# Moving the expert down-projection out of the MLP phase into the attention phases, splitting the first chunk's score loop over two phases, and re-placing the side tasks

A Trainium2 kernel in raw Bass, reviewed for correctness before it was run.

## The reference

~~~python
import numpy as np
import jax
import jax.numpy as jnp
def _softmax(x, axis=-1):
    return jax.nn.softmax(x, axis=axis)
def _gelu(x):
    return jax.nn.gelu(x, approximate=True)
def _silu(x):
    return jax.nn.silu(x)
def _sigmoid(x):
    return jax.nn.sigmoid(x)
def _layernorm(x, axis=-1, eps=1e-05):
    m = jnp.mean(x, axis=axis, keepdims=True)
    v = jnp.var(x, axis=axis, keepdims=True)
    return (x - m) / jnp.sqrt(v + eps)
def _scatter_add(tgt, idx, src, axis=0):
    return tgt.at[idx].add(src)
def _segment_sum(src, seg, n):
    return jax.ops.segment_sum(src, seg, n)
kernel_name = 'mk_prb_d1_jaxref_r8_21286a'
def setup_inputs(seed: int=0):
    np.random.seed(seed)
    _w = jnp.asarray
    def _L0_attn_setup():
        import jax, jax.numpy as jnp
        import numpy as np
        import math
        N_HEAD = 16
        N_EMBD = 128
        HEAD_DIM = N_EMBD // N_HEAD
        ROPE_BASE = 10000.0
        def _rope_cos_sin(T, dh, dtype):
            inv_freq = 1.0 / ROPE_BASE ** (jnp.arange(0, dh, 2, dtype=jnp.float32) / dh)
            freqs = jnp.arange(T, dtype=jnp.float32)[:, None] * inv_freq[None, :]
            cos = jnp.repeat(jnp.cos(freqs), 2, axis=-1).astype(dtype)
            sin = jnp.repeat(jnp.sin(freqs), 2, axis=-1).astype(dtype)
            return (cos, sin)
        def _apply_rope(x, cos, sin):
            x_even = x[..., ::2]
            x_odd = x[..., 1::2]
            x_rot = jnp.stack((-x_odd, x_even), axis=-1).reshape(x.shape)
            return x * cos + x_rot * sin
        key = jax.random.key(seed)
        k1, k2, k3 = jax.random.split(key, 3)
        B, T, C = (2, 256, N_EMBD)
        x = jax.random.normal(k1, (B, T, C), dtype=jnp.float32)
        Wqkv = jax.random.normal(k2, (C, 3 * C), dtype=jnp.float32) * (1.0 / math.sqrt(C))
        Wproj = jax.random.normal(k3, (C, C), dtype=jnp.float32) * (1.0 / math.sqrt(C))
        return {'x': x, 'Wqkv': Wqkv, 'Wproj': Wproj}
    _L0_attn_in = _L0_attn_setup()
    def _L0_ffn_setup():
        import jax, jax.numpy as jnp
        import numpy as np
        B, T, D = (2, 256, 128)
        DCD = 512
        RET = 128
        NEXP = 512
        NKEYS = 64
        H = 4
        KPH = 8
        key = jax.random.key(seed)
        ks = jax.random.split(key, 10)
        s = lambda k, shape, scale: jax.random.normal(k, shape, jnp.float32) * scale
        return {'hidden_states': jax.random.normal(ks[0], (B, T, D), jnp.float32), 'Wg': s(ks[1], (D, DCD), 0.02), 'bg': jnp.zeros((DCD,), jnp.float32), 'Wu': s(ks[2], (D, DCD), 0.02), 'bu': jnp.zeros((DCD,), jnp.float32), 'Wd': s(ks[3], (DCD, D), 0.02), 'bd': jnp.zeros((D,), jnp.float32), 'Wq': s(ks[4], (D, RET * H), 0.02), 'keys': s(ks[5], (H, NKEYS, 2, RET // 2), 0.02), 'down_embed': s(ks[6], (NEXP, D), 0.02), 'up_embed': s(ks[7], (NEXP, D), 0.02)}
    _L0_ffn_in = _L0_ffn_setup()
    _d = {'L0_attn_x': _L0_attn_in['x'], 'L0_attn_Wqkv': _L0_attn_in['Wqkv'], 'L0_attn_Wproj': _L0_attn_in['Wproj'], 'L0_ffn_Wg': _L0_ffn_in['Wg'], 'L0_ffn_bg': _L0_ffn_in['bg'], 'L0_ffn_Wu': _L0_ffn_in['Wu'], 'L0_ffn_bu': _L0_ffn_in['bu'], 'L0_ffn_Wd': _L0_ffn_in['Wd'], 'L0_ffn_bd': _L0_ffn_in['bd'], 'L0_ffn_Wq': _L0_ffn_in['Wq'], 'L0_ffn_keys': _L0_ffn_in['keys'], 'L0_ffn_down_embed': _L0_ffn_in['down_embed'], 'L0_ffn_up_embed': _L0_ffn_in['up_embed']}
    _x0 = _d['L0_attn_x']
    _d['L0_attn_x'] = jax.random.normal(jax.random.fold_in(jax.random.key(seed), 1), (4, 1024, 128), dtype=_x0.dtype)
    del _x0
    return _d
def reference(L0_attn_x, L0_attn_Wqkv, L0_attn_Wproj, L0_ffn_Wg, L0_ffn_bg, L0_ffn_Wu, L0_ffn_bu, L0_ffn_Wd, L0_ffn_bd, L0_ffn_Wq, L0_ffn_keys, L0_ffn_down_embed, L0_ffn_up_embed):
    def _L0_attn_ref(x, Wqkv, Wproj):
        import jax, jax.numpy as jnp
        import numpy as np
        import math
        N_HEAD = 16
        N_EMBD = 128
        HEAD_DIM = N_EMBD // N_HEAD
        ROPE_BASE = 10000.0
        def _rope_cos_sin(T, dh, dtype):
            inv_freq = 1.0 / ROPE_BASE ** (jnp.arange(0, dh, 2, dtype=jnp.float32) / dh)
            freqs = jnp.arange(T, dtype=jnp.float32)[:, None] * inv_freq[None, :]
            cos = jnp.repeat(jnp.cos(freqs), 2, axis=-1).astype(dtype)
            sin = jnp.repeat(jnp.sin(freqs), 2, axis=-1).astype(dtype)
            return (cos, sin)
        def _apply_rope(x, cos, sin):
            x_even = x[..., ::2]
            x_odd = x[..., 1::2]
            x_rot = jnp.stack((-x_odd, x_even), axis=-1).reshape(x.shape)
            return x * cos + x_rot * sin
        B, T, C = x.shape
        H, Dh = (N_HEAD, HEAD_DIM)
        qkv = x @ Wqkv
        q, k, v = jnp.split(qkv, 3, axis=-1)
        Q = q.reshape(B, T, H, Dh).transpose(0, 2, 1, 3)
        K = k.reshape(B, T, H, Dh).transpose(0, 2, 1, 3)
        V = v.reshape(B, T, H, Dh).transpose(0, 2, 1, 3)
        cos, sin = _rope_cos_sin(T, Dh, x.dtype)
        Q = _apply_rope(Q, cos, sin)
        K = _apply_rope(K, cos, sin)
        scores = jnp.einsum('bhqd,bhkd->bhqk', Q, K) / math.sqrt(Dh)
        causal = jnp.tril(jnp.ones((T, T), dtype=bool))
        scores = jnp.where(causal, scores, jnp.finfo(scores.dtype).min)
        attn = jax.nn.softmax(scores, axis=-1)
        y = jnp.einsum('bhqk,bhkd->bhqd', attn, V)
        y = y.transpose(0, 2, 1, 3).reshape(B, T, C)
        return y @ Wproj
    def _L0_ffn_ref(hidden_states, Wg, bg, Wu, bu, Wd, bd, Wq, keys, down_embed, up_embed):
        import jax, jax.numpy as jnp
        import numpy as np
        B, T, D = (2, 256, 128)
        DCD = 512
        RET = 128
        NEXP = 512
        NKEYS = 64
        H = 4
        KPH = 8
        b, t, d = hidden_states.shape
        q = (hidden_states @ Wq).reshape(b, t, 2, H, RET // 2)
        sim = jnp.einsum('btphn,hkpn->pbthk', q, keys)
        sc, ix = jax.lax.top_k(sim, KPH)
        sx, sy = (sc[0], sc[1])
        ixx, ixy = (ix[0], ix[1])
        all_sc = (sx[..., :, None] + sy[..., None, :]).reshape(b, t, H, KPH * KPH)
        all_ix = (ixx[..., :, None] * NKEYS + ixy[..., None, :]).reshape(b, t, H, KPH * KPH)
        scores, pk = jax.lax.top_k(all_sc, KPH)
        idx = jnp.take_along_axis(all_ix, pk, axis=-1)
        de = down_embed[idx]
        ue = up_embed[idx]
        w = jnp.einsum('btd,bthkd->bthk', hidden_states, de)
        w = jax.nn.silu(w) * jax.nn.softmax(scores, axis=-1)
        experts_states = jnp.einsum('bthk,bthkd->btd', w, ue)
        mlp = jax.nn.silu(hidden_states @ Wg + bg) * (hidden_states @ Wu + bu) @ Wd + bd
        return mlp + experts_states
    x = L0_attn_x
    xn = _layernorm(x, axis=-1)
    x = x + _L0_attn_ref(xn, L0_attn_Wqkv, L0_attn_Wproj) + _L0_ffn_ref(xn, L0_ffn_Wg, L0_ffn_bg, L0_ffn_Wu, L0_ffn_bu, L0_ffn_Wd, L0_ffn_bd, L0_ffn_Wq, L0_ffn_keys, L0_ffn_down_embed, L0_ffn_up_embed)
    return x
_drawn_inputs = setup_inputs
def setup_inputs(seed=0):
    import zlib
    import numpy as np
    out = dict(_drawn_inputs(seed))
    spreads = {'L0_ffn_bg': (0.0, 0.8), 'L0_ffn_bu': (0.0, 0.8), 'L0_ffn_bd': (0.0, 0.1)}
    factors = {'L0_ffn_Wg': 4.415,
     'L0_ffn_Wu': 4.352,
     'L0_ffn_Wd': 3.952,
     'L0_ffn_Wq': 8.0,
     'L0_ffn_keys': 8.0,
     'L0_ffn_down_embed': 7.042,
     'L0_ffn_up_embed': 7.631}
    for name, (base, spread) in spreads.items():
        noise = np.random.default_rng([zlib.crc32(name.encode()), seed]).standard_normal(out[name].shape)
        drawn = base * np.exp(spread * noise) if base else spread * noise
        out[name] = jnp.asarray(drawn.astype(out[name].dtype))
    for name, factor in factors.items():
        out[name] = (out[name] * factor).astype(out[name].dtype)
    return out
~~~

## The kernel before

This version passed the check below.

Parts that the change does not touch are left out, as marked.

~~~python
import numpy as np
import concourse.bass as bass
from concourse import mybir
from contextlib import ExitStack
F32 = mybir.dt.float32
BF16 = mybir.dt.bfloat16
ALU = mybir.AluOpType
ACT = mybir.ActivationFunctionType
AX = mybir.AxisListType
START = 1
B, T, D = 4, 1024, 128
H, DH = 16, 8
F = 512
NEXP, NKEYS, RH, KPH = 512, 64, 4, 8
HALF = D // 2
P = 128
NT = T // P
CHUNK = 512
NC = T // CHUNK
TPC = CHUNK // P
NF = F // P
PAIRS = H // 2
GROUPS = H // 4
XI = NEXP // NKEYS
TERMS = [(0, 0), (0, 1), (1, 0), (0, 2), (1, 1), (2, 0)]
KQ = len(TERMS) * DH
ROWS = P // 2
SCALE = float(DH) ** -0.5
MASKED = -1.0e30
EPS = 1e-5
NCAND = 20
def max_units(c):
    units = []
    for i in range(c * TPC, (c + 1) * TPC):
        for k0 in range(0, P * (i + 1), CHUNK):
            w = min(CHUNK, P * (i + 1) - k0)
            n = max(1, CHUNK // w)
            units += [(i, k0, w, list(range(h + e, h + 2 * n, 2))) for h in range(0, H, 2 * n) for e in range(2)]
    return units
def exp_units(c):
    n = 1 + c
    groups = [(g, kt) for g in range(GROUPS) for kt in range((c + 1) * TPC)]
    return [(c * PRODUCTS[0] + k, g, kt, list(range(4 * g + j, 4 * g + j + n)), max(0, kt - c * TPC) * P)
            for k, (g, kt) in enumerate(groups) for j in range(0, 4, n)]
PRODUCTS = [GROUPS * (c + 1) * TPC for c in range(NC)]
def next_tasks():
    tasks = [("xT", c) for c in range(NC)]
    for n in range(NT + 1):
        if n < NT:
            tasks.append(("qkv", n))
        if n >= 1:
            tasks.append(("parts", n - 1))
    return tasks + mlp_tasks()
def mlp_tasks():
    tasks = [(kind, c, f) for c in range(NC) for kind in ("down", "gate") for f in range(NF)]
    return tasks + [("up", c, f) for c in range(NC) for f in range(NF)]
NEXT = {t: k for k, t in enumerate(next_tasks())}
NNEXT = len(NEXT)
NMLP = len(mlp_tasks())
READER = {t: "scalar" if t[0] in ("down", "gate") else "vector" for t in NEXT}
NREAD = {e: sum(r == e for r in READER.values()) for e in ("scalar", "vector")}
RETRIEVAL = [("sim", 0), ("top", 1.5), ("cand", 2.5), ("best", 3.5), ("dif", 4.3), ("weights", 5),
             ("zsum", 6.2), ("zinv", 7), ("keep", 9), ("inside", 14), ("clip", 15)]
STAGES = [kind for kind, _ in RETRIEVAL]
def reads(t):
    return sum(READER[u] == READER[t] for u in NEXT if NEXT[u] <= NEXT[t])
EARLY = 14
PHASES = [("B", len(max_units(0)), 0.7), ("E", EARLY, 0.7), ("C", len(exp_units(0)), 1.2), ("G", 8, 1.0),
          ("D", len(exp_units(1)), 1.25), ("M", NMLP, 1.0)]
def build_slots():
    slots = {}
    line, now, begin = [], 0.0, {}
    for phase, steps, length in PHASES:
        begin[phase] = now
        for k in range(steps):
            line.append((now, phase, k))
            now += length
    total = now
    def put(phase, step, *tasks):
        slots.setdefault((phase, step), []).extend(tasks)
    def put_at(time, *tasks):
        time %= total
        _, phase, k = next((e for e in line if e[0] >= time), line[0])
        put(phase, k, *tasks)
    for n, (phase, start, slack) in enumerate(RETRIEVE_AT):
        for kind, after in RETRIEVAL:
            at = begin[phase] + start + (after if after < 8 else after + slack)
            if kind == "keep":
                for h in range(RH):
                    put_at(at + 1.2 * h, (kind, n, h))
            else:
                put_at(at, (kind, n))
    u = [len(exp_units(c)) for c in range(NC)]
    for e in range(NF):
        put_at(begin["C"] + EXPERTS_AT[0] + 2.4 * e, ("experts", 0, e))
        put_at(begin["D"] + EXPERTS_AT[1] + 2.5 * e, ("experts", 1, e))
        for c in range(NC):
            put("B", 1 + 18 * c + 3 * e, ("hidden", c, e))
    for g in range(GROUPS):
        at = (g + 1) * u[0] // GROUPS + 1
        put(*(("C", at) if at < u[0] else ("G", 0)), ("ycopy", 0, g))
        put(*(("C", at + 2) if at < u[0] else ("G", 1)), ("y", 0, g))
        at = (g + 1) * u[1] // GROUPS + 1
        put(*(("D", at) if at < u[1] else ("M", 0)), ("ycopy", 1, g))
        put(*(("D", at + 1) if at < u[1] else ("M", 1)), ("y", 1, g))
    put("G", 3, ("yT", 0))
    for e in range(NF + 1):
        put("D", 2 + e // 2, ("out", 0, e))
        put("M", 4 + e // 2, ("out", 1, e))
    put("D", 7, ("outT", 0))
    put("M", 3, ("yT", 1))
    put("M", 8, ("outT", 1))
    put("G", 0, ("ln",))
    put("G", 3, ("xn", 0), ("xT", 0))
    put("G", 5, ("xn", 1), ("xT", 1))
    for n in range(NT + 1):
        at = 3 + 48 * n // NT
        if n < NT:
            put("D", at, ("qkv", n))
        if n >= 1:
            put("D", at + 1, ("split", n - 1))
            put("D", at + 2, ("parts", n - 1))
    return slots
RETRIEVE_AT = [("M", 15, 0), ("B", 9, 0), ("B", 26, 0), ("C", 2, 0), ("C", 20, 0), ("C", 60, 0), ("D", 6, 4), ("D", 30, 4)]
EXPERTS_AT = (22, 60)
SLOTS = build_slots()
MAXIMA = {("B", k): [k] for k in range(len(max_units(0)))}
MAXIMA.update({("E", k): [len(MAXIMA) + k] for k in range(EARLY)})
_done = len(MAXIMA)
_left = len(max_units(0)) + len(max_units(1)) - _done
MAXIMA.update({("C", k): range(_done + _left * k // len(exp_units(0)), _done + _left * (k + 1) // len(exp_units(0)))
               for k in range(len(exp_units(0)))})
PREPARE = ("ln", "xn", "xT", "qkv", "split", "parts")
def is_next(phase, t):
    return t[0] in PREPARE or phase == "M" and t[0] in STAGES
class Pass:
    def __init__(self, i, j, base=0):
        self.i, self.j = i, j
        self.base = base
        order = []
        for phase, steps, _ in PHASES:
            if phase in "EG" and i is not None:
                order.append(("negmaxT", "EG".index(phase)))
            for k in range(steps):
                order += [t for t in self.side(phase, k) if t[0] in ("sim", "experts", "y", "yT", "outT")
                          or t[0] in ("hidden", "out") and t[2] == (NF - 1 if t[0] == "hidden" else NF)]
        self.work = {t: k for k, t in enumerate(order)}
        filling = [t for phase, steps, _ in PHASES for k in range(steps) for t in self.side(phase, k)
                   if t in self.work or t[0] in ("hidden", "out")]
        for before, t in zip(filling, filling[1:]):
            assert t[0] not in ("hidden", "out") or t[2] == 0 or before == (t[0], t[1], t[2] - 1)
    def side(self, phase, step):
        return [t for t in SLOTS.get((phase, step), [])
                if (self.j if is_next(phase, t) else self.i) is not None and not (self.i is None and phase != "M")]
    def batch(self, phase, t):
        return self.j if is_next(phase, t) else self.i
FIRST = Pass(None, 0)
NFIRST = len(FIRST.work)
NWORK = len(Pass(0, 1).work)
ALONE = [("ln",), ("xn", 0), ("xT", 0), ("xn", 1), ("xT", 1)]
for _n in range(NT + 1):
    if _n < NT:
        ALONE.append(("qkv", _n))
    if _n >= 1:
        ALONE += [("split", _n - 1), ("parts", _n - 1)]
def loop_pass(i):
    return Pass(i, i + 1, NFIRST + i * NWORK)
LAST = Pass(B - 1, None, NFIRST + (B - 1) * NWORK)
class Steps:
    def __init__(self, engine, sem, per_pass):
        self.engine, self.sem, self.per, self.base, self.n, self.first = engine, sem, per_pass, 0, 0, 0
    def begin(self, p):
# ... lines 173 to 175 left out
        self.n = 0
    def mark(self, ins):
        ins.then_inc(self.sem, 1)
        self.n += 1
        return self.n
    def need(self, n):
        self.engine.wait_ge(self.sem, START + self.base + n)
    def end(self, p):
        if p.i is not None:
            assert self.n == (self.per if p.j is not None else self.per - self.first), (self.n, self.per, self.first)
def build(nc, x, wqkv, wproj, wg, bg, wu, bu, wd, bd, wq, keys, down, up, rope, out):
    ctx = ExitStack()
    with ctx:
        def sb(name, shape, dt=F32):
            return ctx.enter_context(nc.sbuf_tensor(name, shape, dt))
        def sem(name):
            return ctx.enter_context(nc.semaphore(name))
        parts_dram = nc.dram_tensor("parts_scratch", (2, 3, P, T), BF16, kind="Internal").ap()
        negmax_dram = nc.dram_tensor("negmax_scratch", (2, 3, PAIRS, T), BF16, kind="Internal").ap()
# ... lines 195 to 214 left out
        NPT = 3
# ... lines 216 to 238 left out
        VW = (H - 1) * (DH + 1) + 32
# ... lines 240 to 261 left out
        ND = RH * (KPH + XI + NKEYS)
# ... lines 263 to 278 left out
        work = ctx.enter_context(nc.psum_tensor("work", [P, CHUNK], F32))
        mbank = ctx.enter_context(nc.psum_tensor("mbank", [P, 2, CHUNK], F32))
        sbank = ctx.enter_context(nc.psum_tensor("sbank", [P, 4, CHUNK], F32))
        ybank = ctx.enter_context(nc.psum_tensor("ybank", [P, CHUNK], F32))
        workb = work[:, :].bitcast(BF16)
        max_banks = [mbank[:, 0, :], mbank[:, 1, :], sbank[:, 2, :], sbank[:, 3, :]]
        NMB = len(max_banks)
# ... lines 286 to 332 left out
        NLOAD = 15
        NCONST = 11
        NSTACK = (len(TERMS) * 2 + 1) * 2
        NU = [len(exp_units(c)) for c in range(NC)]
        NM = [len(max_units(c)) for c in range(NC)]
        UNITS, MUNITS = sum(NU), sum(NM)
        PRODS = sum(PRODUCTS)
        SETUP = [downT[:, t * P:(t + 1) * P] for t in range(NF)]
        for h in range(RH):
            SETUP += [wqT[:, :], keysT[:, :], wsim[:, 0, h, :], wsim[:, 1, h, :]]
        def filled(e, p, t):
            e.wait_ge(work_filled, START + p.base + p.work[t] + 1)
        def copied(e, p, t):
            e.wait_ge(work_copied, START + p.base + p.work[t] + 1)
        def filled_before(e, p, t=None):
            e.wait_ge(work_filled, START + p.base + (p.work[t] + 1 if t else 0))
        def next_ready(e, b, t):
            e.wait_ge(next_filled, START + b * NNEXT + NEXT[t] + 1)
        def score_banks(k, heads):
            n = len(heads)
# ... lines 353 to 356 left out
        def _(sp):
# ... lines 358 to 370 left out
            ]:
                sp.dma_start(dst, src, allow_slow_non_contiguous=True).then_inc(weights_loaded, 16)
            for s in (x_loaded, res_loaded, parts_stored, parts_loaded, negmax_stored, negmax_loaded,
                      out_stored, xnT_moved, v_moved):
                sp.sem_inc(s, START)
            def load_rows(dst, batch, n0, n1, loaded):
                sp.dma_start(dst, batch[:, :, n0:n1, :].rearrange("b p n d -> (b p) n d")).then_inc(loaded, 16)
            def run(p, rows, next_rows, out_rows):
                i, j = p.i, p.j
# ... lines 380 to 382 left out
                if i is not None:
                    sp.wait_ge(work_copied, START + p.base)
                    load_rows(xres[:, :, :], rows, 0, TPC, res_loaded)
                    for c in range(NC):
                        cols = slice(c * CHUNK, (c + 1) * CHUNK)
                        copied(sp, p, ("negmaxT", c))
                        sp.dma_start(negmax_dram.rearrange("h s j t -> (h s j) t")[:, cols], negmaxT[:, :])\
                            .then_inc(negmax_stored, 16)
                        sp.wait_ge(negmax_stored, START + (i * NC + c + 1) * 16)
                        for hh in range(2):
                            r = HALF * hh + KQ
                            sp.dma_start(qs[r:r + 3, :, cols], negmax_dram[hh][:, :, cols])\
                                .then_inc(negmax_loaded, 16)
                    copied(sp, p, ("outT", 0))
                    sp.dma_start(out_rows[:, :, 0:TPC, :].rearrange("b p n d -> (b p) n d"), osb[:, :, :])\
                        .then_inc(out_stored, 16)
                    load_rows(xres[:, :, :], rows, TPC, NT, res_loaded)
                if j is not None:
                    sp.wait_ge(next_read_vector, START + j * NREAD["vector"] + reads(("parts", NT - 1)))
                    for s in range(3):
                        for a in range(2):
                            sp.dma_start(parts_dram[a, s], partsT[:, a, s, :]).then_inc(parts_stored, 16)
                    sp.wait_ge(scores_filled, START + j * UNITS)
                    sp.dma_start(xnT[:, :], xnT_next[:, :]).then_inc(xnT_moved, 16)
                    sp.wait_ge(parts_stored, START + (j + 1) * (6 * 16))
                    for t, pair in enumerate(TERMS):
                        for a, dst in ((0, qs), (1, ks)):
                            for hh in range(2):
                                src = parts_dram[a, pair[a]].rearrange("(j h d) t -> h d j t", h=2, d=DH)[hh]
                                r = HALF * hh + DH * t
                                sp.dma_start(dst[r:r + DH, :, :], src).then_inc(parts_loaded, 16)
                    for hh in range(2):
                        r = HALF * hh + KQ
# ... lines 416 to 425 left out
            run(LAST, x_v[B - 1:B], None, o_v[B - 1:B])
            sp.wait_ge(out_stored, START + B * NC * 16)
        @block.gpsimd
        def _(pool):
# ... lines 430 to 433 left out
            for m in (ident, identb):
                g.affine_select(out=m[:, :], in_=m[:, :], pattern=[[-1, P]], compare_op=ALU.not_equal, fill=1.0,
                                base=0, channel_multiplier=1).then_inc(consts_made, 1)
            g.affine_select(out=mask_qk[:, :], in_=mask_qk[:, :], pattern=[[-1, P]], compare_op=ALU.is_ge,
                            fill=MASKED, base=0, channel_multiplier=1).then_inc(consts_made, 1)
            g.affine_select(out=mask_kq[:, :], in_=mask_kq[:, :], pattern=[[1, P]], compare_op=ALU.is_ge,
                            fill=MASKED, base=0, channel_multiplier=-1).then_inc(consts_made, 1)
            g.memset(half_neg[:, :], -0.5).then_inc(consts_made, 1)
            g.memset(eps[:, :], EPS).then_inc(consts_made, 1)
# ... lines 443 to 504 left out
            def run(p):
                steps.begin(p)
                if p is FIRST:
                    for t in ALONE:
                        task(p, "D", t)
                for phase, count, _ in PHASES:
                    for k in range(count):
                        for t in p.side(phase, k):
                            task(p, phase, t)
                steps.end(p)
# ... lines 515 to 519 left out
        def _(act):
            a = nc.scalar
            for n, dst in enumerate(SETUP):
                act.wait_ge(setup_filled, n + 1)
                a.activation(dst, work[:, 0:dst.shape[-1]], ACT.Copy).then_inc(setup_copied, 1)
            act.wait_ge(weights_loaded, 16 * NLOAD)
            act.wait_ge(consts_made, NCONST)
            for s in (yT4_ready, edif_ready, probs_ready, next_read_scalar, work_copied):
                act.sem_inc(s, START)
            def task(p, phase, t):
                kind, b = t[0], p.batch(phase, t)
                if kind in ("negmaxT", "sim", "yT") or kind == "hidden" and t in p.work:
                    filled(act, p, t)
                if kind == "negmaxT":
                    act.wait_ge(negmax_stored, START + (b * NC + t[1]) * 16)
                    a.activation(negmaxT[:, :], workb[0:3 * H, 0:CHUNK], ACT.Copy).then_inc(work_copied, 1)
                elif kind == "sim":
                    n = t[1]
                    act.wait_ge(dif_ready, START + b * NT + n)
                    act.wait_ge(pairs_ready, START + (b * NT + n) * RH)
                    a.activation(sim[:, :, :], work[:, :].rearrange("p (g k) -> p g k", k=NKEYS), ACT.Copy)\
                        .then_inc(work_copied, 1)
                elif kind == "weights":
                    n = t[1]
                    act.wait_ge(dif_ready, START + b * NT + n + 1)
                    act.wait_ge(weighed, START + (b * NT + n) * RH)
                    a.activation(edif[:, :], dif[:, :], ACT.Exp).then_inc(edif_ready, 1)
                elif kind == "ycopy":
                    k = t[1] * GROUPS + t[2]
                    act.wait_ge(probs_used, START + b * PRODS + sum(PRODUCTS[:t[1]])
                                + (t[2] + 1) * PRODUCTS[t[1]] // GROUPS)
                    filled_before(act, p, ("y", (k - 1) // GROUPS, (k - 1) % GROUPS) if k else None)
                    a.activation(yT4[:, :], ybank[:, :], ACT.Copy).then_inc(yT4_ready, 1)
                elif kind == "yT":
                    a.activation(yT[:, :], work[:, :], ACT.Copy).then_inc(work_copied, 1)
                elif kind == "hidden" and t in p.work:
                    filled_before(act, p)
                    a.activation(hidden_sum[:, t[1], :], work[:, :], ACT.Identity, bias=bd_sb[:, 0:1])\
                        .then_inc(work_copied, 1)
            def silu(p, t):
                kind, c, f = t
                if p.i is not None:
                    filled_before(act, p, ("out", c, NF))
                next_ready(act, p.j, t)
                src = mbank[:, next_bank(t), :]
                if kind == "down":
                    a.activation(sexp[:, c, f, :], src, ACT.Silu).then_inc(next_read_scalar, 1)
                else:
                    a.activation(sgate[:, c, f, :], src, ACT.Silu, bias=bg_sb[:, f:f + 1])\
                        .then_inc(next_read_scalar, 1)
            def exponentials(p, c, n):
                prod, gr, kt, heads, q0 = exp_units(c)[n]
                k = sum(NU[:c]) + n
                act.wait_ge(scores_filled, START + p.i * UNITS + k + 1)
                act.wait_ge(probs_used, START + p.i * PRODS + max(prod + 1 - NPT, 0))
                j = heads[0] % 4
                a.activation(pT[:, prod % NPT, j:j + len(heads), q0:CHUNK], score_banks(k, heads)[:, :, q0:CHUNK],
                             ACT.Exp, scale=SCALE).then_inc(probs_ready, 1)
            def run(p):
                for phase, count, _ in PHASES:
                    for k in range(count):
                        if k == 0 and phase in "EG" and p.i is not None:
                            task(p, phase, ("negmaxT", "EG".index(phase)))
                        if phase in "CD" and p.i is not None:
                            exponentials(p, "CD".index(phase), k)
                        if phase == "M" and p.j is not None and READER[mlp_tasks()[k]] == "scalar":
                            silu(p, mlp_tasks()[k])
                        for t in p.side(phase, k):
                            task(p, phase, t)
            run(FIRST)
            with act.Fori(0, B - 1) as i:
                run(loop_pass(i))
            run(LAST)
        @block.vector
        def _(dve):
            v = nc.vector
            TOP_STEPS = 1 + 2 * RH + 4 + 2 + RH + 2
            steps = Steps(dve, dve_steps, NT + 5 * NT + (1 + 3) + (2 + 3) + NT * TOP_STEPS + NC * GROUPS)
            dve.wait_ge(weights_loaded, 16 * NLOAD)
            for s in (stats_done, xn_ready, qk_copied, parts_ready, max_read, negmax_ready, dif_ready,
                      zinv_ready, kept_ready, clipped_ready, next_read_vector, dve_steps):
                dve.sem_inc(s, START)
            def choose(p, phase, t):
                kind, n, b = t[0], t[1], p.batch(phase, t)
                xs, ys = top[:, 0:RH, :], top[:, RH:2 * RH, :]
                def wide(ap, w):
                    return ap.to_broadcast([P, RH, w])
                if kind == "top":
                    copied(dve, p, ("sim", n))
# ... lines 609 to 723 left out
            def task(p, phase, t):
# ... lines 725 to 731 left out
                if kind == "experts":
                    v.tensor_tensor(gT[:, t[1], t[2], :], work[:, :], sexp[:, t[1], t[2], :], ALU.mult)\
                        .then_inc(work_copied, 1)
                elif kind == "y":
                    gr = t[2]
# ... lines 737 to 739 left out
                    v.tensor_tensor(ytm[:, :, 4 * gr:4 * gr + 4, :], wv[:, :, :, 0:DH],
                                    yinv[:, :, :].unsqueeze(3).to_broadcast([P, TPC, 4, DH]), ALU.mult)\
                        .then_inc(work_copied, 1)
                elif kind == "outT":
                    c = t[1]
                    dve.wait_ge(res_loaded, START + 16 * (b * NC + c + 1))
                    dve.wait_ge(out_stored, START + 16 * (b * NC + c))
                    v.tensor_tensor(osb[:, :, :], work[:, :].rearrange("p (n d) -> p n d", d=D), xres[:, :, :],
                                    ALU.add).then_inc(work_copied, 1)
                elif kind == "out" and t in p.work:
                    v.tensor_tensor(oT[:, :], work[:, :], hidden_sum[:, t[1], :], ALU.add).then_inc(work_copied, 1)
            def max_unit(i, k, unit):
                it, k0, w, heads = unit
                dve.wait_ge(max_filled, START + i * MUNITS + k + 1)
# ... lines 754 to 756 left out
            def negated(p, c):
                dve.wait_ge(max_read, START + p.i * MUNITS + sum(NM[:c + 1]))
                n = slice(c * TPC, (c + 1) * TPC)
                m = pmax[:, n, 0, :]
# ... lines 761 to 803 left out
        def _(pe):
            t_ = nc.tensor
            pe.wait_ge(weights_loaded, 16 * NLOAD)
            pe.wait_ge(consts_made, NCONST)
            n = 0
            def setup_done(ins):
                nonlocal n
                ins.then_inc(setup_filled, 1)
                n += 1
                pe.wait_ge(setup_copied, n)
            for t in range(NF):
                setup_done(t_.transpose(work[:, 0:P], down_sb[:, t, :], ident[:, :]))
# ... lines 816 to 821 left out
            for s in (work_filled, max_filled, scores_filled, probs_used, next_filled):
                pe.sem_inc(s, START)
            def tokens(c):
                return slice(c * CHUNK, (c + 1) * CHUNK)
            def task(p, phase, t):
                kind, b = t[0], p.batch(phase, t)
                if kind in ("hidden", "out"):
                    c, e = t[1:]
                    last = NF - 1 if kind == "hidden" else NF
                    if e == 0:
                        pe.wait_ge(work_copied, START + p.base + p.work[kind, c, last])
                    if kind == "hidden":
                        pair = (wd_sb[:, e, :], hT[:, c, e, :])
                    elif e == 0:
                        pair = (wproj_sb[:, :], yT[:, :])
                    else:
                        pair = (up_sb[:, e - 1, :], gT[:, c, e - 1, :])
                    ins = t_.matmul(work[:, :], pair[0], pair[1], start=e == 0, stop=e == last)
                    if e == last:
                        ins.then_inc(work_filled, 1)
                    return
                if t not in p.work:
                    return
                pe.wait_ge(work_copied, START + p.base + p.work[t])
                if kind == "negmaxT":
                    pe.wait_ge(negmax_ready, START + b * NC + t[1] + 1)
                    for n in range(TPC):
                        ins = t_.transpose(workb[:, n * P:(n + 1) * P], negmax_pad[:, n, :], identb[:, :])
                elif kind == "sim":
                    n = t[1]
                    if phase == "M":
                        pe.wait_ge(xnT_moved, START + 16 * (b + 1))
                    ins = t_.matmul(work[:, :], xnT[:, n * P:(n + 1) * P],
                                    wsim[:, :, :, :].rearrange("p a h k -> p (a h k)"), start=True, stop=True)
                elif kind == "y":
                    k = t[1] * GROUPS + t[2]
                    pe.wait_ge(yT4_ready, START + b * NC * GROUPS + k + 1)
                    for n in range(TPC):
                        ins = t_.transpose(work[:, n * P:(n + 1) * P], yT4[:, n * P:(n + 1) * P], ident[:, :])
                elif kind == "yT":
                    for n in range(TPC):
                        ins = t_.transpose(work[:, n * P:(n + 1) * P],
                                           ytm[:, n, :, :].rearrange("p h d -> p (h d)"), ident[:, :])
                elif kind == "experts":
                    pe.wait_ge(coef_ready, START + b * NT + (t[1] + 1) * TPC)
                    for n in range(TPC):
                        ins = t_.transpose(work[:, n * P:(n + 1) * P], coef[:, n, t[2] * P:(t[2] + 1) * P],
                                           ident[:, :])
                elif kind == "outT":
                    for n in range(TPC):
                        ins = t_.transpose(work[:, n * P:(n + 1) * P], oT[:, n * P:(n + 1) * P], ident[:, :])
                ins.then_inc(work_filled, 1)
            def ahead(b, t):
                kind, n, k = t[0], t[-1], NEXT[t]
                bank = mbank[:, k % 2, :]
                if k < 2:
                    pe.wait_ge(max_read, START + b * MUNITS)
                else:
                    before = [u for u in NEXT if NEXT[u] == k - 2][0]
                    if READER[before] == "scalar":
                        pe.wait_ge(next_read_scalar, START + b * NREAD["scalar"] + reads(before))
                    else:
                        pe.wait_ge(next_read_vector, START + b * NREAD["vector"] + reads(before))
                if kind == "xT":
                    pe.wait_ge(xn_ready, START + b * NT + (n + 1) * TPC)
                    for m in range(TPC):
                        ins = t_.transpose(bank[:, m * P:(m + 1) * P], xn[:, n * TPC + m, :], ident[:, :])
                elif kind == "qkv":
                    if n % TPC == 0:
                        pe.wait_ge(next_read_vector, START + b * NREAD["vector"] + reads(("xT", n // TPC)))
                    ins = t_.matmul(bank[:, 0:3 * D], xnT_next[:, n * P:(n + 1) * P], wqkv_sb[:, :],
                                    start=True, stop=True)
                elif kind == "parts":
                    pe.wait_ge(parts_ready, START + b * NT + n + 1)
                    for a in range(2):
                        for s in range(3):
                            m = 3 * a + s
                            ins = t_.transpose(mbankb[k % 2][:, m * P:(m + 1) * P],
                                               parts[:, n % 2, s, a * D:(a + 1) * D], identb[:, :])
                else:
                    w = {"down": downT, "gate": wg_sb, "up": wu_sb}[kind]
                    ins = t_.matmul(bank, w[:, n * P:(n + 1) * P], xnT[:, tokens(t[1])], start=True, stop=True)
                ins.then_inc(next_filled, 1)
            def side(p, phase, k):
                for t in p.side(phase, k):
                    if t in NEXT:
                        ahead(p.j, t)
                    else:
                        task(p, phase, t)
            def max_unit(i, k, unit):
                it, k0, w, heads = unit
                if k >= NMB:
                    pe.wait_ge(max_read, START + i * MUNITS + k - NMB + 1)
                elif k == 0:
                    pe.wait_ge(next_read_vector, START + (i + 1) * NREAD["vector"])
                for s, h in enumerate(heads):
                    r = slice(HALF * (h % 2), HALF * (h % 2) + ROWS)
                    diag = k0 + w == P * (it + 1)
                    ins = t_.matmul(max_banks[k % NMB][:, s * w:(s + 1) * w], qs[r, h // 2, it * P:(it + 1) * P],
                                    ks[r, h // 2, k0:k0 + w], start=True, stop=not diag)
                    if diag:
                        ins = t_.matmul(max_banks[k % NMB][:, (s + 1) * w - P:(s + 1) * w], identb[:, :],
                                        mask_qk[:, :], start=False, stop=True)
                ins.then_inc(max_filled, 1)
            def scores(i, c, k, unit):
                _, gr, kt, heads, q0 = unit
                pe.wait_ge(probs_ready, START + i * UNITS + max(k - 1, sum(NU[:c])))
                banks = score_banks(k, heads)
                for j, h in enumerate(heads):
                    r = slice(HALF * (h % 2), HALF * (h % 2) + ROWS)
                    diag = kt >= c * TPC
                    ins = t_.matmul(banks[:, j, q0:CHUNK], ks[r, h // 2, kt * P:(kt + 1) * P],
                                    qs[r, h // 2, c * CHUNK + q0:(c + 1) * CHUNK], start=True, stop=not diag)
                    if diag:
                        ins = t_.matmul(banks[:, j, q0:q0 + P], identb[:, :], mask_kq[:, :], start=False, stop=True)
                ins.then_inc(scores_filled, 1)
            def values(i, c, m):
                n = NU[c] // PRODUCTS[c]
                prod, gr, kt, _, q0 = exp_units(c)[m * n]
                pe.wait_ge(probs_ready, START + i * UNITS + sum(NU[:c]) + (m + 1) * n)
                if kt == 0:
                    pe.wait_ge(yT4_ready, START + i * NC * GROUPS + c * GROUPS + gr)
                last = kt == (c + 1) * TPC - 1
                for j in range(4):
                    v0 = (4 * gr + j) * (DH + 1)
                    ins = t_.matmul(ybank[32 * j:32 * j + 32, q0:CHUNK], vaug[:, kt, v0:v0 + 32],
                                    pT[:, prod % NPT, j, q0:CHUNK], start=kt == 0, stop=last)
                ins.then_inc(probs_used, 1)
            units = max_units(0) + max_units(1)
            def attention(p, c):
                i = p.i
                pe.wait_ge(negmax_loaded, START + (i * NC + c + 1) * 2 * 16)
                if c == 0:
                    pe.wait_ge(v_moved, START + 16 * (i + 1))
                pairs = exp_units(c)
                base = sum(NU[:c])
                for n, unit in enumerate(pairs):
                    maxima = list(MAXIMA.get(("CD"[c], n), []))
                    for m in maxima[:1]:
                        max_unit(i, m, units[m])
                    scores(i, c, base + n, unit)
                    for m in maxima[1:2]:
                        max_unit(i, m, units[m])
                    done = (n - 1) // (NU[c] // PRODUCTS[c]) - 1
                    if n % (NU[c] // PRODUCTS[c]) == 1 and done >= 0:
                        values(i, c, done)
                    for m in maxima[2:]:
                        max_unit(i, m, units[m])
                    side(p, "CD"[c], n)
                values(i, c, PRODUCTS[c] - 1)
            def run(p):
                if p is FIRST:
                    for t in ALONE:
                        if t in NEXT:
                            ahead(p.j, t)
                else:
                    pe.wait_ge(parts_loaded, START + (p.i + 1) * (NSTACK * 16))
                    for phase, steps, _ in PHASES:
                        if phase in "EG":
                            task(p, phase, ("negmaxT", "EG".index(phase)))
                        if phase in "BEG":
                            for k in range(steps):
                                for m in MAXIMA.get((phase, k), []):
                                    max_unit(p.i, m, units[m])
                                side(p, phase, k)
                        if phase in "CD":
                            attention(p, "CD".index(phase))
                if p.j is not None:
                    pe.wait_ge(xnT_moved, START + 16 * (p.j + 1))
                for k, t in enumerate(mlp_tasks()):
                    if p.j is not None:
                        ahead(p.j, t)
                    side(p, "M", k)
            run(FIRST)
            with pe.Fori(0, B - 1) as i:
                run(loop_pass(i))
            run(LAST)
_INS = ['L0_attn_x', 'L0_attn_Wqkv', 'L0_attn_Wproj', 'L0_ffn_Wg', 'L0_ffn_bg', 'L0_ffn_Wu', 'L0_ffn_bu', 'L0_ffn_Wd',
        'L0_ffn_bd', 'L0_ffn_Wq', 'L0_ffn_keys', 'L0_ffn_down_embed', 'L0_ffn_up_embed']
def rope_table():
    inv = np.float32(1.0) / np.float32(10000.0) ** (np.arange(0, DH, 2, dtype=np.float32) / np.float32(DH))
    angle = np.arange(T, dtype=np.float32)[:, None] * inv[None, :].astype(np.float32)
    cos = np.repeat(np.cos(angle), 2, axis=-1)
    sin = np.repeat(np.sin(angle), 2, axis=-1) * np.tile(np.array([-1.0, 1.0], np.float32), DH // 2)
    return np.stack([cos, sin]).astype(np.float32)
def kernel(**inputs):
    import concourse.bacc as bacc
# ... lines 1009 to 1012 left out
    args = [nc.dram_tensor(n, a.shape, mybir.dt.from_np(a.dtype), kind="ExternalInput").ap()
            for n, a in arrays.items()]
    out = nc.dram_tensor("out_0", (B, T, D), F32, kind="ExternalOutput").ap()
# ... lines 1016 to 1018 left out
~~~

## The change

The schedule is rebalanced so that the closing MLP phase shrinks from 24 steps to 16. The eight expert down-projection matmuls leave the look-ahead `mbank` pipeline and become ordinary `work`-bank tasks in phase B of the following pass. There PE fills the bank and ACT applies Silu into `sexp`. The last `LATE = 12` score units of chunk 0 move into phase G, so the chunk-1 maximum transpose, its DMA and the next batch's layernorm overlap with exponentials. Retrieval, hidden, output and qkv tasks get new slots to suit the new phase lengths.

~~~diff
--- before.py
+++ after.py
@@ -51,23 +51,24 @@
         if n >= 1:
             tasks.append(("parts", n - 1))
     return tasks + mlp_tasks()
 def mlp_tasks():
-    tasks = [(kind, c, f) for c in range(NC) for kind in ("down", "gate") for f in range(NF)]
+    tasks = [("gate", c, f) for c in range(NC) for f in range(NF)]
     return tasks + [("up", c, f) for c in range(NC) for f in range(NF)]
 NEXT = {t: k for k, t in enumerate(next_tasks())}
 NNEXT = len(NEXT)
 NMLP = len(mlp_tasks())
-READER = {t: "scalar" if t[0] in ("down", "gate") else "vector" for t in NEXT}
+READER = {t: "scalar" if t[0] == "gate" else "vector" for t in NEXT}
 NREAD = {e: sum(r == e for r in READER.values()) for e in ("scalar", "vector")}
 RETRIEVAL = [("sim", 0), ("top", 1.5), ("cand", 2.5), ("best", 3.5), ("dif", 4.3), ("weights", 5),
              ("zsum", 6.2), ("zinv", 7), ("keep", 9), ("inside", 14), ("clip", 15)]
 STAGES = [kind for kind, _ in RETRIEVAL]
 def reads(t):
     return sum(READER[u] == READER[t] for u in NEXT if NEXT[u] <= NEXT[t])
+LATE = 12
 EARLY = 14
-PHASES = [("B", len(max_units(0)), 0.7), ("E", EARLY, 0.7), ("C", len(exp_units(0)), 1.2), ("G", 8, 1.0),
-          ("D", len(exp_units(1)), 1.25), ("M", NMLP, 1.0)]
+PHASES = [("B", len(max_units(0)), 0.7), ("E", EARLY, 0.7), ("C", len(exp_units(0)) - LATE, 1.4), ("G", LATE, 0.9),
+          ("D", len(exp_units(1)), 1.25), ("M", NMLP, 1.35)]
 def build_slots():
     slots = {}
     line, now, begin = [], 0.0, {}
     for phase, steps, length in PHASES:
@@ -94,43 +95,53 @@
     for e in range(NF):
         put_at(begin["C"] + EXPERTS_AT[0] + 2.4 * e, ("experts", 0, e))
         put_at(begin["D"] + EXPERTS_AT[1] + 2.5 * e, ("experts", 1, e))
         for c in range(NC):
-            put("B", 1 + 18 * c + 3 * e, ("hidden", c, e))
+            put(*(("B", HIDDEN_AT + e), ("E", 2 + 3 * e))[c], ("hidden", c, e))
+            put("B", DOWN_AT + 2 * (NF * c + e), ("down", c, e))
+    last_c = u[0] - LATE
+    def c_step(k):
+        return ("C", k) if k < last_c else ("G", k - last_c)
     for g in range(GROUPS):
         at = (g + 1) * u[0] // GROUPS + 1
-        put(*(("C", at) if at < u[0] else ("G", 0)), ("ycopy", 0, g))
-        put(*(("C", at + 2) if at < u[0] else ("G", 1)), ("y", 0, g))
+        put(*(c_step(at) if at < u[0] else ("D", 0)), ("ycopy", 0, g))
+        put(*(c_step(at + 2) if at < u[0] else ("D", 1)), ("y", 0, g))
         at = (g + 1) * u[1] // GROUPS + 1
         put(*(("D", at) if at < u[1] else ("M", 0)), ("ycopy", 1, g))
         put(*(("D", at + 1) if at < u[1] else ("M", 1)), ("y", 1, g))
-    put("G", 3, ("yT", 0))
+    put("D", 4, ("yT", 0))
     for e in range(NF + 1):
-        put("D", 2 + e // 2, ("out", 0, e))
-        put("M", 4 + e // 2, ("out", 1, e))
-    put("D", 7, ("outT", 0))
+        put("D", 5 + e // 2, ("out", 0, e))
+        put("M", 4 + e // 3, ("out", 1, e))
+    put("D", 10, ("outT", 0))
     put("M", 3, ("yT", 1))
     put("M", 8, ("outT", 1))
-    put("G", 0, ("ln",))
-    put("G", 3, ("xn", 0), ("xT", 0))
-    put("G", 5, ("xn", 1), ("xT", 1))
+    put("C", last_c - 6, ("ln",))
+    put("G", 0, ("xn", 0))
+    put("G", 3, ("xT", 0))
+    put("G", 2, ("xn", 1))
+    put("G", 6, ("xT", 1))
     for n in range(NT + 1):
-        at = 3 + 48 * n // NT
+        at = 1 + 50 * n // NT
+        if n >= 1:
+            put("D", at - 1, ("split", n - 1))
         if n < NT:
             put("D", at, ("qkv", n))
         if n >= 1:
-            put("D", at + 1, ("split", n - 1))
-            put("D", at + 2, ("parts", n - 1))
+            put("D", at + 1, ("parts", n - 1))
     return slots
-RETRIEVE_AT = [("M", 15, 0), ("B", 9, 0), ("B", 26, 0), ("C", 2, 0), ("C", 20, 0), ("C", 60, 0), ("D", 6, 4), ("D", 30, 4)]
-EXPERTS_AT = (22, 60)
+RETRIEVE_AT = [("M", 9.5, 0), ("B", 4.5, 0), ("B", 20, 0), ("C", 2, 0), ("C", 20, 0), ("G", 1, 0), ("D", 10, 0),
+               ("D", 28, 0)]
+EXPERTS_AT = (23, 50)
+HIDDEN_AT, DOWN_AT = 31, 13
 SLOTS = build_slots()
 MAXIMA = {("B", k): [k] for k in range(len(max_units(0)))}
 MAXIMA.update({("E", k): [len(MAXIMA) + k] for k in range(EARLY)})
 _done = len(MAXIMA)
 _left = len(max_units(0)) + len(max_units(1)) - _done
-MAXIMA.update({("C", k): range(_done + _left * k // len(exp_units(0)), _done + _left * (k + 1) // len(exp_units(0)))
-               for k in range(len(exp_units(0)))})
+_steps = len(exp_units(0)) - LATE
+MAXIMA.update({("C", k): range(_done + _left * k // _steps, _done + _left * (k + 1) // _steps)
+               for k in range(_steps)})
 PREPARE = ("ln", "xn", "xT", "qkv", "split", "parts")
 def is_next(phase, t):
     return t[0] in PREPARE or phase == "M" and t[0] in STAGES
 class Pass:
@@ -141,9 +152,9 @@
         for phase, steps, _ in PHASES:
             if phase in "EG" and i is not None:
                 order.append(("negmaxT", "EG".index(phase)))
             for k in range(steps):
-                order += [t for t in self.side(phase, k) if t[0] in ("sim", "experts", "y", "yT", "outT")
+                order += [t for t in self.side(phase, k) if t[0] in ("sim", "down", "experts", "y", "yT", "outT")
                           or t[0] in ("hidden", "out") and t[2] == (NF - 1 if t[0] == "hidden" else NF)]
         self.work = {t: k for k, t in enumerate(order)}
         filling = [t for phase, steps, _ in PHASES for k in range(steps) for t in self.side(phase, k)
                    if t in self.work or t[0] in ("hidden", "out")]
@@ -527,9 +538,9 @@
             for s in (yT4_ready, edif_ready, probs_ready, next_read_scalar, work_copied):
                 act.sem_inc(s, START)
             def task(p, phase, t):
                 kind, b = t[0], p.batch(phase, t)
-                if kind in ("negmaxT", "sim", "yT") or kind == "hidden" and t in p.work:
+                if kind in ("negmaxT", "sim", "down", "yT") or kind == "hidden" and t in p.work:
                     filled(act, p, t)
                 if kind == "negmaxT":
                     act.wait_ge(negmax_stored, START + (b * NC + t[1]) * 16)
                     a.activation(negmaxT[:, :], workb[0:3 * H, 0:CHUNK], ACT.Copy).then_inc(work_copied, 1)
@@ -549,8 +560,11 @@
                     act.wait_ge(probs_used, START + b * PRODS + sum(PRODUCTS[:t[1]])
                                 + (t[2] + 1) * PRODUCTS[t[1]] // GROUPS)
                     filled_before(act, p, ("y", (k - 1) // GROUPS, (k - 1) % GROUPS) if k else None)
                     a.activation(yT4[:, :], ybank[:, :], ACT.Copy).then_inc(yT4_ready, 1)
+                elif kind == "down":
+                    filled_before(act, p)
+                    a.activation(sexp[:, t[1], t[2], :], work[:, :], ACT.Silu).then_inc(work_copied, 1)
                 elif kind == "yT":
                     a.activation(yT[:, :], work[:, :], ACT.Copy).then_inc(work_copied, 1)
                 elif kind == "hidden" and t in p.work:
                     filled_before(act, p)
@@ -561,13 +575,9 @@
                 if p.i is not None:
                     filled_before(act, p, ("out", c, NF))
                 next_ready(act, p.j, t)
                 src = mbank[:, next_bank(t), :]
-                if kind == "down":
-                    a.activation(sexp[:, c, f, :], src, ACT.Silu).then_inc(next_read_scalar, 1)
-                else:
-                    a.activation(sgate[:, c, f, :], src, ACT.Silu, bias=bg_sb[:, f:f + 1])\
-                        .then_inc(next_read_scalar, 1)
+                a.activation(sgate[:, c, f, :], src, ACT.Silu, bias=bg_sb[:, f:f + 1]).then_inc(next_read_scalar, 1)
             def exponentials(p, c, n):
                 prod, gr, kt, heads, q0 = exp_units(c)[n]
                 k = sum(NU[:c]) + n
                 act.wait_ge(scores_filled, START + p.i * UNITS + k + 1)
@@ -579,10 +589,10 @@
                 for phase, count, _ in PHASES:
                     for k in range(count):
                         if k == 0 and phase in "EG" and p.i is not None:
                             task(p, phase, ("negmaxT", "EG".index(phase)))
-                        if phase in "CD" and p.i is not None:
-                            exponentials(p, "CD".index(phase), k)
+                        if phase in "CGD" and p.i is not None:
+                            exponentials(p, int(phase == "D"), k + (NU[0] - LATE if phase == "G" else 0))
                         if phase == "M" and p.j is not None and READER[mlp_tasks()[k]] == "scalar":
                             silu(p, mlp_tasks()[k])
                         for t in p.side(phase, k):
                             task(p, phase, t)
@@ -852,8 +862,11 @@
                     if phase == "M":
                         pe.wait_ge(xnT_moved, START + 16 * (b + 1))
                     ins = t_.matmul(work[:, :], xnT[:, n * P:(n + 1) * P],
                                     wsim[:, :, :, :].rearrange("p a h k -> p (a h k)"), start=True, stop=True)
+                elif kind == "down":
+                    ins = t_.matmul(work[:, :], downT[:, t[2] * P:(t[2] + 1) * P], xnT[:, tokens(t[1])],
+                                    start=True, stop=True)
                 elif kind == "y":
                     k = t[1] * GROUPS + t[2]
                     pe.wait_ge(yT4_ready, START + b * NC * GROUPS + k + 1)
                     for n in range(TPC):
@@ -898,9 +911,9 @@
                             m = 3 * a + s
                             ins = t_.transpose(mbankb[k % 2][:, m * P:(m + 1) * P],
                                                parts[:, n % 2, s, a * D:(a + 1) * D], identb[:, :])
                 else:
-                    w = {"down": downT, "gate": wg_sb, "up": wu_sb}[kind]
+                    w = {"gate": wg_sb, "up": wu_sb}[kind]
                     ins = t_.matmul(bank, w[:, n * P:(n + 1) * P], xnT[:, tokens(t[1])], start=True, stop=True)
                 ins.then_inc(next_filled, 1)
             def side(p, phase, k):
                 for t in p.side(phase, k):
@@ -947,29 +960,28 @@
                     ins = t_.matmul(ybank[32 * j:32 * j + 32, q0:CHUNK], vaug[:, kt, v0:v0 + 32],
                                     pT[:, prod % NPT, j, q0:CHUNK], start=kt == 0, stop=last)
                 ins.then_inc(probs_used, 1)
             units = max_units(0) + max_units(1)
-            def attention(p, c):
-                i = p.i
-                pe.wait_ge(negmax_loaded, START + (i * NC + c + 1) * 2 * 16)
-                if c == 0:
+            def attention(p, phase):
+                i, c = p.i, int(phase == "D")
+                n0, n1 = {"C": (0, NU[0] - LATE), "G": (NU[0] - LATE, NU[0]), "D": (0, NU[1])}[phase]
+                if phase in "CD":
+                    pe.wait_ge(negmax_loaded, START + (i * NC + c + 1) * 2 * 16)
+                if phase == "C":
                     pe.wait_ge(v_moved, START + 16 * (i + 1))
-                pairs = exp_units(c)
-                base = sum(NU[:c])
-                for n, unit in enumerate(pairs):
-                    maxima = list(MAXIMA.get(("CD"[c], n), []))
+                for n in range(n0, n1):
+                    maxima = list(MAXIMA.get((phase, n - n0), []))
                     for m in maxima[:1]:
                         max_unit(i, m, units[m])
-                    scores(i, c, base + n, unit)
-                    for m in maxima[1:2]:
+                    scores(i, c, sum(NU[:c]) + n, exp_units(c)[n])
+                    for m in maxima[1:]:
                         max_unit(i, m, units[m])
                     done = (n - 1) // (NU[c] // PRODUCTS[c]) - 1
                     if n % (NU[c] // PRODUCTS[c]) == 1 and done >= 0:
                         values(i, c, done)
-                    for m in maxima[2:]:
-                        max_unit(i, m, units[m])
-                    side(p, "CD"[c], n)
-                values(i, c, PRODUCTS[c] - 1)
+                    side(p, phase, n - n0)
+                if n1 == NU[c]:
+                    values(i, c, PRODUCTS[c] - 1)
             def run(p):
                 if p is FIRST:
                     for t in ALONE:
                         if t in NEXT:
@@ -978,15 +990,15 @@
                     pe.wait_ge(parts_loaded, START + (p.i + 1) * (NSTACK * 16))
                     for phase, steps, _ in PHASES:
                         if phase in "EG":
                             task(p, phase, ("negmaxT", "EG".index(phase)))
-                        if phase in "BEG":
+                        if phase in "BE":
                             for k in range(steps):
                                 for m in MAXIMA.get((phase, k), []):
                                     max_unit(p.i, m, units[m])
                                 side(p, phase, k)
-                        if phase in "CD":
-                            attention(p, "CD".index(phase))
+                        if phase in "CGD":
+                            attention(p, phase)
                 if p.j is not None:
                     pe.wait_ge(xnT_moved, START + 16 * (p.j + 1))
                 for k, t in enumerate(mlp_tasks()):
                     if p.j is not None:
~~~

## The check

The check is the build for the chip, then a run in the instruction-level simulator with its race detector on. The run must end, and the outputs must be finite and agree with the reference within bounds. The ways it can end:

A. it passes
B. a data race: two accesses to the same memory (SBUF, PSUM or DRAM) that nothing orders, a PSUM bank conflict among them
C. a semaphore race: a wait that different increments can meet, or an increment or clear that is not ordered with a wait and can change what the wait sees
D. deadlock or hang: instructions wait on each other for ever, whether the build finds the cycle, the simulator stops, or the run times out
E. NaN or inf turns up in an output or on the way
F. wrong values: finite, but they differ from the reference by more than the check allows
G. a read of memory that was never written or still holds another tile's data, or an access out of bounds
H. the build refuses the kernel: no space, an operand or instruction that the hardware rules do not allow, or a check of the builder such as low-precision accumulation
I. the chip stops the program with an error

## The review, before the run

Counts first. `max_units` gives 44 + 108 = 152 units and `exp_units` gives 64 + 64. NMLP is 16, NNEXT is 34, and NREAD is 8 scalar and 26 vector. Phases are B 44, E 14, C 52, G 12, D 64, M 16. Maxima are 44 + 14 + 94, and the 94 all fall in C's 52 steps. None remain for G, so `negmaxT 1` at G's start can be met.

**Split chunk 0.** PE runs n = 0..51 in C and 52..63 in G. ACT adds `NU[0] - LATE` in G, so indices agree. Values 0..11 are issued by n = 49, 12..14 at n = 53, 57 and 61, and 15 at G's end through `if n1 == NU[c]`. `ycopy (0,3)` moved to D 0, before chunk 1's first value at D 3, which waits for it.

**qs in G.** SP now writes chunk-1 negmax rows while PE reads `qs` for chunk 0. The columns are disjoint (512..1023 against 0..511). The same kind of overlap already existed in E.

**PSUM.** Chunk 0 keeps its score banks and G has no maxima. `xT` in `mbank` waits `max_read` for the whole pass. D waits `negmax_loaded`, which follows every maximum read.

**down on `work`.** `down` is in `Pass.work`, in ACT's `filled` list and in PE's `task`, and is no longer in NEXT, so `side` routes it correctly. PE waits `work_copied` for every earlier task, including the previous pass's `experts`. ACT's overwrite of `sexp` therefore follows DVE's last read. `experts (0,e)` sits at C 17 to 22, after the last `down` at B 27, through the same chain.

**xnT.** PE waited `xnT_moved` for this batch in the previous M. The overwriting DMA waits for all of this pass's `scores_filled`, well after B. The last `sim` is at D 23.

**Accumulation chains in `work`.** `hidden 0` is B 31..34, between `sim 2` at B 29 and E. `hidden 1` is E 2, 5, 8, 11, after `negmaxT 0`. `out 0` is D 5..7, with `yT 0` at D 4 and `sim 6` no earlier than D 8. `out 1` is M 4..5, before `sim 0` and `outT 1` at M 8. The contiguity assertion holds.

**Least trusted: ACT and PE in M.** `silu` for gate (1,0) at M 4 waits `filled_before(act, p, ("out", c, NF))`, which PE fills only in M 5. PE reaches it through `ahead(gate(1,1))`, which needs gate (0,3) read; ACT does that at M 3. The chain also needs `yT 1` copied, again ACT at M 3. So it progresses. One step later PE would need gate (1,0) itself and the two would lock. `4 + e // 3` ends at M 5, just inside.

**Retrieval across the pass edge.** Tile 0 now has keep heads 0 and 1 at M 14 and M 15, and heads 2 and 3 at B 0 and B 1. `batch` maps M to j and B to the next i, the same batch. FIRST does the M part and LAST skips it, matching `per - first`. `inside` remains in B. Even an early `coef` write would follow `sim 0`, which PE fills after `experts (1,3)` at D 46. Every tile's clip precedes the next tile's sim; the closest pair is B 28 and B 29. Unseen DVE and Pool lines could hide a pass-relative step index here, but tile 0 already crossed the edge between zinv and keep.

**Look-ahead order.** Slots give xT 0 (G 3), xT 1 (G 6), qkv 0 (D 1), qkv 1 (D 7), parts 0 (D 8), and so on, matching NEXT. `split n-1` now precedes `qkv n`, which only relaxes buffer reuse. FIRST keeps its old order.

**M to B.** `mbank` reuse waits for all 26 vector reads. `sgate` reuse is ordered through `out`.

**coef.** `experts 0` (C 17 to 22) lies between clip 3 (C 13) and inside 4 (C 25). `experts 1` starts at D 40, after clip 7 at D 35.

**Numerics and space.** The `down` matmul keeps its operands, shapes and F32 PSUM output. It fills one 512-column bank, the limit the Trainium skill's PSUM page sets. No allocation is added.

A 0.82, B 0.04, C 0.02, D 0.06, E 0.005, F 0.02, G 0.01, H 0.02, I 0.005

Forecast: A.

## The result

The version passed the check.

## An earlier try

An earlier version of this change deadlocked:

~~~text
DeadlockException: Deadlock detected!
simulate(): machine quiescent with 22 timeline(s) still parked — deadlock:
  core 0 I-1966: parked on SemWait { wait: SyncWait { sync_type: semaphore, id: 111, ant_name: Some("work_filled"), wait_mode: sem_ge_reg, wait_value: None, wait_reg: Some("Activation_tmp_1962") }, receive_overhead_ns: 4 }
  core 0 I-239: parked on SemWait { wait: SyncWait { sync_type: semaphore, id: 112, ant_name: Some("work_copied"), wait_mode: sem_ge_reg, wait_value: None, wait_reg: Some("SP_tmp_236") }, receive_overhead_ns: 0 }
  core 0 I-4503: parked on SemWait { wait: SyncWait { sync_type: semaphore, id: 111, ant_name: Some("work_filled"), wait_mode: sem_ge_reg, wait_value: None, wait_reg: Some("DVE_tmp_4500") }, receive_overhead_ns: 7 }
  core 0 I-4505: parked on DeviceAcquire { device: Engine { engine: DVE, component: WAIT_STAGE }, role: OTHER, parts: DeviceParts { mask: 65535, mode: 0 } }
  core 0 I-7727: parked on DeviceAcquire { device: Engine { engine: PE, component: WAIT_STAGE }, role: OTHER, parts: DeviceParts { mask: 65535, mode: 0 } }
[cut]
~~~

From that version to this one:

~~~diff
--- before.py
+++ after.py
@@ -105,19 +105,19 @@
         at = (g + 1) * u[0] // GROUPS + 1
         put(*(c_step(at) if at < u[0] else ("D", 0)), ("ycopy", 0, g))
         put(*(c_step(at + 2) if at < u[0] else ("D", 1)), ("y", 0, g))
         at = (g + 1) * u[1] // GROUPS + 1
         put(*(("D", at) if at < u[1] else ("M", 0)), ("ycopy", 1, g))
         put(*(("D", at + 1) if at < u[1] else ("M", 1)), ("y", 1, g))
     put("D", 4, ("yT", 0))
     for e in range(NF + 1):
         put("D", 5 + e // 2, ("out", 0, e))
-        put("M", 4 + e // 2, ("out", 1, e))
+        put("M", 4 + e // 3, ("out", 1, e))
     put("D", 10, ("outT", 0))
     put("M", 3, ("yT", 1))
     put("M", 8, ("outT", 1))
     put("C", last_c - 6, ("ln",))
     put("G", 0, ("xn", 0))
     put("G", 3, ("xT", 0))
     put("G", 2, ("xn", 1))
     put("G", 6, ("xT", 1))
     for n in range(NT + 1):
~~~

## Which parts matter

Each of these was run through the same check:

- the change without its part at lines 553 to 584 (from `elif kind == "yT":`) of the kernel before: deadlocked ("DeadlockException: Deadlock detected! / simulate(): machine quiescent with 11 timeline(s) still parked — deadlock: /   core 0 I-146: parked on SemWait { wait: SyncWait { sync_type: semaphore, id: 112, ant_name: Some("work_copied"), wait_mode: sem_ge_reg, wait_value: None, wait_reg: Some("SP_tmp_143") }, receive_overhead_ns: 0 }")

## Why

**The M phase, where the margin is one step.** PE runs `ahead(p.j, t)` and then `side(p, "M", k)` in each step. ACT runs `silu` before its own side tasks. The step list is now gate (0,0..3) at M 0..3, gate (1,0..3) at M 4..7, then the ups. `silu` for gate (1,0) waits `filled_before(act, p, ("out", c, NF))`, so at M 4 ACT needs the increment that PE gives after out (1,4).

In this version `4 + e // 3` puts out (1,0..2) at M 4 and out (1,3..4) at M 5. Before reaching the M 5 outputs, PE passes `ahead` for gate (1,1). That waits for the task two places earlier in NEXT, gate (0,3), which ACT reads at M 3. ACT also copies `yT` 1 at M 3, and out (1,0) needs that copy. Everything PE needs from ACT therefore stands before ACT's wait in ACT's order.

**The earlier try decides this.** `4 + e // 2` put out (1,4) at M 6.
- PE's M 6 begins with `ahead` for gate (1,2), NEXT index 24. It waits for index 22, gate (1,0), which is the fifth scalar read of the pass. Out (1,4) comes after that wait.
- ACT had given four scalar reads and stood at M 4 on `work_filled`, ahead of the activation that gives the fifth.

Each waits for an increment that the other issues only after its own wait. FIRST skips ACT's wait because `p.i` is None, so the first loop trip already locks.

The tool text shows an Activation wait on `work_filled`. PE's semaphore is not in the printed lines; its wait is read from the code. The diff between the two versions is this one line, and the result turned from deadlock to pass.

The kernel before used the same `e // 2` safely. There the first chunk-1 `silu` was down (1,0) at step 8. Dropping the down tasks from `mlp_tasks()` brought the first chunk-1 `silu` forward to step 4.

**`down` in the `work` bank.** PE fills only after `pe.wait_ge(work_copied, START + p.base + p.work[t])`, so every fill needs exactly one copy increment. ACT supplies it with `a.activation(sexp[:, t[1], t[2], :], work[:, :], ACT.Silu).then_inc(work_copied, 1)`. The same chain puts DVE's last `experts` read of `sexp` before the overwrite.

The run without lines 553 to 584 deadlocked. In that version `down` has no ACT branch, so `down` (0,0) at B 13 is filled and never counted as copied. PE then stops at `down` (0,1), B 15, and ACT stops on `filled` for it.

That part also restores ACT's `if phase in "CD"`, which loses the twelve exponentials of G. The B stop comes first in program order, so the run does not test the G edit separately.

**Chunk 0 over C and G.** ACT's index `k + (NU[0] - LATE if phase == "G" else 0)` and PE's `n0, n1` both give 52..63 in G. The last product is issued only `if n1 == NU[c]`. Issued at C's end, it would wait for exponentials whose scores PE issues later in G, and PE would block itself (not run). `ycopy (0,3)` at D 0 comes before the first chunk-1 product at D 3, which waits for it through `yT4_ready`.

**Reuse of `qs` and `coef`.** In G the SP queue writes `qs` columns 512..1023 while PE reads 0..511. `experts` (0) at C 17 to 22 lies between clip 3 at C 13 and inside 4 at C 25. The passing run had the race detector on and raised nothing.

**Not settled.** No run isolates the G exponentials, the retrieval placement or the `ln`, `xn`, `xT` slots. Whether gate's wait on `out` is still needed, now that `silu` no longer writes `sexp`, was not run. Nothing shown says whether the new schedule is faster.

## On a chip

The M-phase order is fixed by program order and semaphore counts in the code, so different timings on a chip should not reopen that cycle; no chip run is shown. The cost of mixing functions on ACT is open: `down`'s Silu at B 13 and B 15 now surrounds the Exp of `weights` for tile 1 at B 14. The Trainium skill's page on ScalarE activation LUTs puts about 2.7 µs on each switch to a different table set, but does not say which set holds Silu.

## The review in hindsight

The forecast was right, and the deciding step was "Least trusted: ACT and PE in M." The review placed both engines in code order there, with `ahead` before `side` on PE and `silu` at M 4 on ACT, and found that PE's M 5 needs gate (0,3) read and `yT 1` copied, both done by ACT at M 3.

It then wrote "One step later PE would need gate (1,0) itself and the two would lock." The earlier try had its last `out` exactly one step later and deadlocked.

It also named the pieces around the ACT branch that the part-removal run took out, pieces which that run kept: `down` in `Pass.work`, in ACT's `filled` list and in PE's `task`. It listed the routing but did not quote ACT's `then_inc(work_copied, 1)` for `down`, the increment on which the rest of the chain depends. That is a small omission and did not affect the result.

## What to carry to other kernels

When tasks are removed from a software-pipelined list, recount every wait that ties a step of the list to a side task placed by step number. Here the consumer's wait moved from step 8 to step 4. The earlier try left the last side task at step 6 and deadlocked; with it at step 5 the kernel passed. Write out each engine's order inside a step, look-ahead wait before side task, and check that what releases a wait never stands behind that wait's own result. When a task joins a counted shared buffer, check that its consumer gives the one increment that the next fill waits for.
